# A change to a kernel

A Trainium2 kernel in raw Bass. Each change is traced through the code before it is run; then its result is given, and at the end why.

## The inputs

From the reference program:

~~~python
kernel_name = 'mk_flamingo_gated_d1_seqx_r4_48e99e'
~~~

The reference program's inputs, by name, type and shape:

~~~text
x: float32 [4, 1024, 256]
ctx_1024: float32 [4, 77, 256]
_lenS2: int32 [4]
g_xattn: float32 [1]
g_ffn: float32 [1]
L0_xattn_W: float32 [256, 256]
L0_xattn_b: float32 [256]
L0_ffn_router_w: float32 [8, 256]
L0_ffn_w_gate: float32 [8, 512, 256]
L0_ffn_w_up: float32 [8, 512, 256]
L0_ffn_w_down: float32 [8, 256, 512]
~~~

## The kernel

This version passes the check below. Parts that the changes do not touch are left out, as marked.

~~~python
import concourse.bass as bass
from concourse import mybir
from contextlib import ExitStack
F32 = mybir.dt.float32
F32R = mybir.dt.float32r
F16 = mybir.dt.float16
BF16 = mybir.dt.bfloat16
I32 = mybir.dt.int32
U32 = mybir.dt.uint32
ALU = mybir.AluOpType
ACT = mybir.ActivationFunctionType
AX = mybir.AxisListType
P = 128
BATCH, SEQ, D = 4, 1024, 256
CTX = 77
NE, HID, TOPK = 8, 512, 2
N = BATCH * SEQ
DC, HC = D // P, HID // P
G = 4
GROUPS = N // (G * P)
NT = N // P
QT = SEQ // P
KR = 96
# ... lines 24 to 44 stand in the diff
def moe_flamingo(nc, x, xT, ctx_rows, ctxT, lens, g_x, g_f, w_rows, wT, b_row, b_col, router, weights, out):
    xn_rows = nc.dram_tensor("xn_rows", (N + P, ROW), F32, kind="Internal").ap()
    es = ExitStack()
    with es:
        def sb(name, shape, dt=F32, stack=es):
            return stack.enter_context(nc.sbuf_tensor(name, shape, dt))
        def pb(name, shape, stack):
            return stack.enter_context(nc.psum_tensor(name, shape, F32))
        def sem(name):
# ... lines 54 to 95 stand in the diff
        ones_row = sb("ones_row", [1, CTX], F32, a)
        kst = sb("kst", [KR, BATCH, 6], F32, a)
        kmv = sb("kmv", [KR, BATCH, 2], F32, a)
        lens_i = sb("lens_i", [G, BATCH], I32, a)
        lens_f = sb("lens_f", [G, BATCH], F32, a)
        graw = sb("graw", [P, 2], F32, a)
        kpos = sb("kpos", [G, G, KR], F32, a)
        tri = sb("tri", [P, P], BF16, a)
# ... lines 104 to 110 stand in the diff
        ssq = sb("ssq", [P, 2, G], F32, a)
        mv = sb("mv", [P, G, 2], F32, a)
        mx = sb("mx", [P, 2, G], F32, a)
# ... lines 114 to 143 left out
        rank = sb("rank", [P, UNITS], I32, a)
        low_i = sb("low_i", [P, CU], I32, a)
        low = sb("low", [P, UNITS], F32, a)
        high = sb("high", [P, UNITS], I32, a)
        starts = sb("starts", [P, UNITS, NE], F32, a)
        first = sb("first", [P, UNITS], F32, a)
        col = sb("col", [P, UNITS], F32, a)
        sign = sb("sign", [P, TILES], F32, a)
# ... lines 152 to 184 stand in the diff
        lens_loaded = sem("lens_loaded")
        gates_loaded = sem("gates_loaded")
        values_loaded = sem("values_loaded")
        pool_consts = sem("pool_consts")
# ... lines 189 to 195 left out
        wr_ready = sem("wr_ready")
        wr_copied = sem("wr_copied")
        vw_ready = sem("vw_ready")
# ... lines 199 to 206 stand in the diff
        negmean_ready = sem("negmean_ready")
        ssq_ready = sem("ssq_ready")
        var_ready = sem("var_ready")
# ... lines 210 to 230 left out
        counts_ready = sem("counts_ready")
        tile_hot = sem("tile_hot")
        list_ready = sem("list_ready")
# ... lines 234 to 253 stand in the diff
        xT_loaded = [sem(f"xT_loaded{i}") for i in range(2)]
# ... lines 255 to 275 stand in the diff
        def _(sp):
            x_v = x.rearrange("(n p) d -> p n d", p=P)
            out_v = out[0:N, :].rearrange("(n p) d -> p n d", p=P)
            xn_v = xn_rows[0:N, :].rearrange("(n p) d -> p n d", p=P)
            xT_v = xT.rearrange("(c p) n -> p c n", p=P)
            def load_x(g):
                sp.dma_start(xg[:, slot_of(g):slot_of(g) + G], x_v[:, g * G:(g + 1) * G, :]
# ... lines 283 to 291 stand in the diff
            sp.wait_ge(kr_zeroed, 1)
            sp.dma_start(kr[0:CTX, :, :], ctx_rows.rearrange("b k d -> k b d")).then_inc(keys_loaded, 16)
            sp.dma_start(kr[CTX:CTX + NE, :, :], router.unsqueeze(1).to_broadcast([NE, BATCH, D])
# ... lines 295 to 299 left out
            sp.wait_ge(scores_ready, 1)
            load_xT(2)
            load_x(2)
            sp.wait_ge(ssq_ready, 1)
            load_x(3)
            for k in range(GROUPS):
                if k + 3 < GROUPS:
                    sp.wait_ge(scores_ready, k + 2)
                    load_xT(k + 3)
                sp.wait_ge(attn_used, k + 1)
                sp.dma_start(out_v[:, k * G:(k + 1) * G, :], xg[:, slot_of(k):slot_of(k) + G]
                             ).then_inc(x2_stored[k % 2], 16)
                if k > 0:
                    store_xn(k - 1)
                if k + 4 < GROUPS:
                    if k > 0:
# ... lines 316 to 343 stand in the diff
            gp = nc.gpsimd
            exact = dict(allow_small_or_imprecise_dtypes=True)
            gp.memset(ones[:], 1.0).then_inc(ones_ready, 1)
            gp.memset(ident[:], 1.0)
            gp.memset(krT[:, :, :, CTX + NE:KR], 1.0)
            gp.memset(kpos[:], -1.0)
            gp.memset(one8[:], 1.0).then_inc(pool_consts, 1)
            pool.wait_ge(pool_consts, 1)
            gp.affine_select(out=ident[:], in_=ident[:], pattern=[[-1, P]], compare_op=ALU.is_equal,
                             fill=0.0, base=0, channel_multiplier=1).then_inc(pool_consts, 1)
# ... lines 354 to 357 left out
            gp.affine_select(out=kpos[:], in_=kpos[:], pattern=[[-1, G], [0, KR]], compare_op=ALU.is_equal,
                             fill=-1.0, base=0, channel_multiplier=1).then_inc(mask_steps, 1)
            pool.wait_ge(lens_loaded, 16)
            gp.tensor_copy(lens_f[:], lens_i[:]).then_inc(pool_consts, 1)
            pool.wait_ge(pool_consts, 3)
            pool.wait_ge(mask_steps, 2)
            for b in range(BATCH):
                gp.tensor_scalar(krow[:, b], kpos[:].rearrange("p t k -> p (t k)"), lens_f[:, b:b + 1], MASKED,
                                 ALU.is_ge, ALU.mult)
                gp.tensor_scalar(qrow[:, b], qpos[:], lens_f[:, b:b + 1], None, ALU.is_ge).then_inc(masks_ready, 1)
            gp.memset(tri[:], 1.0)
            gp.memset(carry[:, 0], 0.0)
            gp.memset(pad_tile[:], 0.0).then_inc(pool_consts, 1)
            pool.wait_ge(pool_consts, 4)
            gp.affine_select(out=tri[:], in_=tri[:], pattern=[[1, P]], compare_op=ALU.is_gt,
                             fill=0.0, base=0, channel_multiplier=-1)
            gp.iota(code[:, 0:NT // 2], [[P, NT // 2]], base=1, channel_multiplier=1, **exact)
            gp.iota(code[:, NT // 2:NT], [[-P, NT // 2]], base=-1, channel_multiplier=-1, **exact)
# ... lines 376 to 384 stand in the diff
            done = [0]
            def step(ins):
                done[0] += 1
                ins.then_inc(pool_steps, 1)
                pool.wait_ge(pool_steps, done[0])
# ... lines 390 to 399 left out
            def normed_rows(k):
                q = k % 2
                pool.wait_ge(bias2_ready, k + 1)
                if k >= 2:
                    pool.wait_ge(xn_stored[q], 16 * (k // 2))
# ... lines 405 to 407 left out
            def routed(k):
                q = k % 2
                pool.wait_ge(chosen, k + 1)
                gp.tensor_tensor(picks[:, k], oh[:, k, 0], oh[:, k, 1], ALU.add).then_inc(picks_ready, 1)
                pool.wait_ge(gap_exp_ready, k + 1)
                gp.tensor_scalar(ed1[:], ed[:, q], 1.0, None, ALU.add).then_inc(gap_sum_ready, 1)
# ... lines 414 to 418 left out
                gp.tensor_tensor(carry[:, k + 1], carry[:, k], npicks[:], ALU.add).then_inc(carry_ready, 1)
            def weighed(k):
# ... lines 421 to 425 left out
                step(gp.tensor_tensor(cw[:], oh[:, k], wk[:].unsqueeze(3).to_broadcast(both), ALU.mult))
                gp.tensor_tensor(pay[:, q, :, CW:ROW], cw[:, 0], cw[:, 1], ALU.add).then_inc(rows_ready, 1)
            scaled_exp(0)
            scaled_exp(1)
            for k in range(GROUPS):
                if k + 2 < GROUPS:
                    scaled_exp(k + 2)
# ... lines 433 to 449 stand in the diff
                pool.wait_ge(x2_stored[r], 16 * GROUPS // 2)
# ... lines 451 to 462 stand in the diff
                act.dma_start(dst, src).then_inc(done, 16)
            load(lens_i[:], lens.to_broadcast([G, BATCH]), lens_loaded)
            load(graw[:, 0:1], g_x.to_broadcast([P, 1]), gates_loaded)
            load(graw[:, 1:2], g_f.to_broadcast([P, 1]), gates_loaded)
            load(w_sb[:], w_rows.rearrange("(c p) d -> p c d", p=P), values_loaded)
            load(bcol[:], b_col, values_loaded)
            load(wT_sb[:, :, 0:D], wT.rearrange("(c p) d -> p c d", p=P), values_loaded)
# ... lines 470 to 481 left out
            nc.scalar.copy(wT_sb[:, :, D:OW], ET[:, 0:DC * NE].rearrange("p (c k) -> p c k", c=DC)).then_inc(wr_copied, 1)
# ... lines 483 to 502 left out
            def copy_expT(g):
                act.wait_ge(expT_ready, g + 1)
                nc.scalar.copy(eT[:], ET[0:CTX, :]).then_inc(expT_copied, 1)
            def exp_gap(k):
                act.wait_ge(gap_ready, k + 1)
                nc.scalar.activation(ed[:, k % 2], dl[:], ACT.Exp, scale=float(D) ** 0.5).then_inc(gap_exp_ready, 1)
# ... lines 509 to 513 left out
            for b in range(BATCH):
                act.wait_ge(vw_ready, b + 1)
                nc.scalar.copy(vw[:, b], O[0:CTX, b, 0:OW]).then_inc(vw_copied, 1)
# ... lines 517 to 520 left out
            for k in range(GROUPS):
                inverse_sqrt(k + 2)
                if k + 2 < GROUPS:
                    exponentials(k + 2)
                exp_gap(k)
                if k + 3 < GROUPS:
# ... lines 527 to 592 stand in the diff
            tt, ts, stt = v.tensor_tensor, v.tensor_scalar, v.scalar_tensor_tensor
            both = [P, TOPK, G, NE]
            def per_expert(a):
                return a.unsqueeze(2).to_broadcast([P, G, NE])
# ... lines 597 to 609 left out
            for b in range(BATCH):
                ts(kr[:, b], kr[:, b], kmv[:, b, 0:1], None, ALU.subtract).then_inc(keys_centred, 1)
            dve.wait_ge(pool_consts, 5)
            steps = [0]
            def mark(ins):
                steps[0] += 1
                ins.then_inc(dve_steps, 1)
                return steps[0]
            def after(step):
                dve.wait_ge(dve_steps, step)
            def by_tile(g):
                return S[:, g % 2, 0:G * KR].rearrange("p (t k) -> p t k", t=G)
            def negated_means(g):
                dve.wait_ge(scores_ready, g + 1)
                ts(negmean[:, g % 2], by_tile(g)[:, :, CTX + NE], -1.0 / D, None, ALU.mult).then_inc(negmean_ready, 1)
# ... lines 625 to 637 left out
            def negated_maxima(g):
                q = g % 2
                stt(out=nb[:, q], in0=mx[:, q], scalar=-1.0, in1=rt[:, q, 0:G],
                    op0=ALU.mult, op1=ALU.mult).then_inc(negmax_ready, 1)
# ... lines 642 to 647 left out
            def own_ranks(k):
                dve.wait_ge(ranks_ready, k + 1)
                at = k % 2 * RANKS
# ... lines 651 to 685 left out
            for k in range(GROUPS):
# ... lines 687 to 689 left out
                at = slot_of(k)
# ... lines 691 to 694 left out
                tt(out=lg1[:], in0=O[:, :, D:OW], in1=sr[:, q], op=ALU.add).then_inc(attn_used, 1)
# ... lines 696 to 710 left out
                ts(ve[:, q, G:2 * G], mv[:, :, 1], EPS, float(D), ALU.add, ALU.mult).then_inc(var_ready, 1)
# ... lines 712 to 725 left out
                stt(out=nmr2[:, q], in0=mv[:, :, 0], scalar=-1.0, in1=rstd2[:, q],
                    op0=ALU.mult, op1=ALU.mult).then_inc(bias2_ready, 1)
                after(largest)
                tt(out=dl[:], in0=m8[:, :, 1], in1=m8[:, :, 0], op=ALU.subtract).then_inc(gap_ready, 1)
# ... lines 730 to 735 left out
                tt(out=oh[:, k], in0=iota_e[:].unsqueeze(1).unsqueeze(1).to_broadcast(both),
                   in1=mi[:, :, 0:TOPK].rearrange("p t e -> p e t").unsqueeze(3).to_broadcast(both),
                   op=ALU.is_equal).then_inc(chosen, 1)
# ... lines 739 to 750 left out
            last_group = GROUPS - 1
# ... lines 752 to 754 left out
            dve.wait_ge(chosen, GROUPS)
            ranked = unit_ranks(last_group, own_ranks(last_group))
# ... lines 757 to 767 stand in the diff
            after(begun)
            after(mark(tt(out=starts[:], in0=oh[:].rearrange("p g c t e -> p (g c t) e"),
                          in1=start[:].unsqueeze(1).to_broadcast([P, UNITS, NE]), op=ALU.mult)))
# ... lines 771 to 792 stand in the diff
            empty = mark(ts(none[:], listed, 0.0, pad_row[:], ALU.is_equal, ALU.mult))
            after(upper)
            sized = mark(stt(out=size[:], in0=sign[:], scalar=1.0, in1=listed, op0=ALU.add, op1=ALU.mult))
            after(empty)
            shifted = mark(stt(out=shift[:], in0=sign[:], scalar=-float(N // 4), in1=none[:], op0=ALU.mult, op1=ALU.add))
# ... lines 798 to 852 stand in the diff
            def keep_busy(bank, count):
                cols = bank.shape[-1] // P
                for _ in range(count):
                    mm(bank, ones[:], ones[:].unsqueeze(1).to_broadcast([P, cols, P]), start=True, stop=True)
            pe.wait_ge(ones_ready, 1)
            keep_busy(O[:, G - 1], 28)
            pe.wait_ge(pool_consts, 2)
# ... lines 860 to 865 left out
            pe.wait_ge(krT_copied, BATCH)
            def scores(g):
# ... lines 868 to 872 left out
                at = g * G * P % SEQ // G
# ... lines 874 to 892 left out
            for b in range(BATCH):
# ... lines 894 to 896 left out
                mm(O[0:CTX, b, 0:OW], ones_row[:], brow[:], start=False, stop=True).then_inc(vw_ready, 1)
# ... lines 898 to 908 left out
            def ranks(k):
                pe.wait_ge(picks_ready, k + 1)
                at = k % 2 * RANKS
# ... lines 912 to 916 left out
                mm(to, tri[:], picks[:, k], start=False, stop=True).then_inc(ranks_ready, 1)
            transpose_exp(0)
            pe.wait_ge(vw_copied, BATCH)
# ... lines 920 to 922 left out
            for k in range(GROUPS):
# ... lines 924 to 930 left out
                if k + 3 < GROUPS:
                    scores(k + 3)
                if k + 2 < GROUPS:
                    transpose_exp(k + 2)
            pe.wait_ge(carry_ready, GROUPS)
# ... lines 936 to 1014 stand in the diff
    import concourse.bacc as bacc
    from concourse.bass_utils import run_bass_kernel_spmd
    rows = np.asarray(x).reshape(N, D)
# ... lines 1018 to 1023 left out
    gate, up, down = (by_chunk(np.asarray(w).transpose(0, 2, 1)) for w in (L0_ffn_w_gate, L0_ffn_w_up, L0_ffn_w_down))
    weights = np.concatenate([np.stack([gate, up], axis=3).reshape(NE, P, HALVES, DOWN),
# ... lines 1026 to 1044 left out
~~~

## The check

Each version is built for the chip and then run in the instruction-level simulator with its race detector on. The run must end, and the outputs must be finite and agree with the reference within bounds. A version can fail by a data race, a semaphore race, a deadlock, NaN or inf, wrong values, a read of memory that it has not written, or a refusal by the build. The simulator fills memory that was never written with NaN and refuses most reads of bytes that still belong to an earlier tile. The race detector takes semaphore waits and drains, with what follows from them, as order. Queue order serves between TensorE's matmuls and transposes, except in the row-tile case below; on another engine it does not order a compute instruction's write after an earlier compute instruction's read, whatever the distance. It also counts as data races, when nothing orders them, two engines on one PSUM bank and 32-partition quadrant, reads included; two matmuls from different row tiles of one tiling mode into one bank and quadrant; and two Pool instructions in which different Q7 cores both read or both write the same 16 partitions, the cores being counted from each operand's start partition. A wait on an engine's compute instruction covers its earlier compute instructions. Most reads of SBUF or PSUM bytes last written under another tensor's name are refused, padding included.

## Change 1, to the kernel above

~~~diff
--- before.py
+++ after.py
@@ -24,21 +24,21 @@
 OW = D + NE
 EPS = 1e-5
 MASKED = -float(2 ** 100)
-TILES = (TOPK * N - NE) // P + NE
-TW = TILES + 1
+PT = 2 * P
+PAIRS = (TOPK * N - NE) // PT + NE
+LEAST = TOPK * N // PT
+TILES = 2 * PAIRS
 UNITS = TOPK * NT
 CU = TOPK * G
+CHUNK = 2 * CU
 ROW = D + NE
 CW = D
-XR = 8
-AHEAD = 6
-TURNS = (TILES - 2) // XR
-HALF_CODE = N // 2
+XR = 4
+AHEAD = 3
 DOWN = 2 * HID
 HALVES, HW = DC, DOWN + HC // DC * D
-CUTS = 4
-PIECE = HALVES * HW // CUTS
-EARLY, LATE = 3, 3
+HALF = HID // 2
+DW = HC // DC * D
 XS = 5
 RANKS = G * NE
 COUNTS, LIST = 2 * RANKS, P
@@ -54,42 +54,24 @@
             return es.enter_context(nc.semaphore(name))
         ident = sb("ident", [P, P])
         gates = sb("gates", [P, 2])
-        tile_expert = sb("tile_expert", [1, TILES], I32)
-        skewed = sb("skewed", [1, 1], I32)
-        tiles_used = sb("tiles_used", [1, 1], I32)
+        pair_expert = sb("pair_expert", [1, PAIRS], I32)
+        pairs_used = sb("pairs_used", [1, 1], I32)
         pad_tile = sb("pad_tile", [P, ROW])
         idx = sb("idx", [P, TILES], I32)
-        lo = ExitStack()
-        raw = [sb(f"raw{h}", [P, NE, HW], F32, lo) for h in range(HALVES)]
-        lo.close()
-        first_half = ExitStack()
-        sb("raw0_before", [P, (NE - LATE) * HW], F32, first_half)
-        qrow = sb("qrow", [G, BATCH, SEQ // G], BF16, first_half)
-        qpos = sb("qpos", [G, SEQ // G], F16, first_half)
-        krow = sb("krow", [G, BATCH, G * KR], BF16, first_half)
-        squares = sb("squares", [P, G, D], F32, first_half)
-        brow = sb("brow", [1, OW], F32, first_half)
-        first_half.close()
-        second_half = ExitStack()
-        sb("raw1_before", [P, (2 * NE - LATE) * HW], F32, second_half)
-        xTg = sb("xTg", [P, 2, DC, G * P], F32, second_half)
-        ex = sb("ex", [P, 2, G, CTX], F32, second_half)
-        exn = sb("exn", [P, 2, G, CTX], F32, second_half)
-        ctxT_sb = sb("ctxT_sb", [P, DC, BATCH * CTX], F32, second_half)
-        wT_sb = sb("wT_sb", [P, DC, OW], F32, second_half)
-        second_half.close()
-        w_low = [sb(f"w_low{h}", [P, NE * HW], F32R) for h in range(HALVES)]
-        li = ExitStack()
-        sb("first_experts", [P, EARLY * HW], F32, li)
-        at_low = sb("at_low", [P, UNITS, P], F16, li)
-        at_tile = sb("at_tile", [P, UNITS, TW], F16, li)
-        li.close()
-        w_high0 = sb("w_high0", [P, NE * HW], F32R)
+        raw = sb("raw", [P, NE, HALVES * HW])
         a = ExitStack()
+        xTg = sb("xTg", [P, 2, DC, G * P], F32, a)
+        ex = sb("ex", [P, 2, G, CTX], F32, a)
+        exn = sb("exn", [P, 2, G, CTX], F32, a)
+        ctxT_sb = sb("ctxT_sb", [P, DC, BATCH * CTX], F32, a)
+        wT_sb = sb("wT_sb", [P, DC, OW], F32, a)
+        qrow = sb("qrow", [G, BATCH, SEQ // G], BF16, a)
+        qpos = sb("qpos", [G, SEQ // G], F16, a)
+        krow = sb("krow", [G, BATCH, G * KR], BF16, a)
+        squares = sb("squares", [P, G, D], F32, a)
+        brow = sb("brow", [1, OW], F32, a)
         kr = sb("kr", [KR, BATCH, D], F32, a)
         w_sb = sb("w_sb", [P, DC, D], F32, a)
-        xg = sb("xg", [P, XS * G, D], F32, a)
-        pay = sb("pay", [P, 2, G, ROW], F32, a)
         vw = sb("vw", [CTX, BATCH, OW], F32, a)
         krT = sb("krT", [P, BATCH, DC, KR], F32, a)
         bcol = sb("bcol", [P, DC], F32, a)
@@ -104,7 +86,7 @@
         ones = sb("ones", [P, P], BF16, a)
         iota_e = sb("iota_e", [P, NE], F32, a)
         iota_p = sb("iota_p", [P, P], F16, a)
-        iota_t = sb("iota_t", [P, TW], F16, a)
+        iota_t = sb("iota_t", [P, TILES], F16, a)
         code = sb("code", [P, NT], F32, a)
         pad_row = sb("pad_row", [P, 1], F32, a)
         negmean = sb("negmean", [P, 2, G], F32, a)
@@ -152,33 +134,34 @@
         size = sb("size", [P, TILES], F32, a)
         none = sb("none", [P, TILES], F32, a)
         shift = sb("shift", [P, TILES], F32, a)
-        need = sb("need", [1, NE], F32, a)
-        skew_f = sb("skew_f", [1, 1], F32, a)
-        soon = sb("soon", [1, NE], F32, a)
-        J = sb("J", [1, TILES], F32, a)
+        J = sb("J", [1, PAIRS], F32, a)
         nti = sb("nti", [P, NE], I32, a)
         nts = sb("nts", [P, NE], I32, a)
         ntf = sb("ntf", [P, NE], F32, a)
         cum = sb("cum", [P, NE], F32, a)
         start = sb("start", [P, NE], F32, a)
         one8 = sb("one8", [P, NE], F32, a)
-        past = sb("past", [1, TILES, NE], F32, a)
-        tex = sb("tex", [1, TILES], F32, a)
+        past = sb("past", [1, PAIRS, NE], F32, a)
+        tex = sb("tex", [1, PAIRS], F32, a)
+        xg = sb("xg", [P, XS * G, D], F32, a)
+        pay = sb("pay", [P, 2, G, ROW], F32, a)
+        at_low = sb("at_low", [P, UNITS, P], F16, a)
+        at_tile = sb("at_tile", [P, UNITS, TILES], F16, a)
         S = pb("S", [P, 2, 512], a)
         ET = pb("ET", [P, 512], a)
         L = pb("L", [P, 512], a)
         O = pb("O", [P, G, 512], a)
         a.close()
-        w_high = [w_high0, sb("w_high1", [P, NE * HW], F32R)]
-        xt = sb("xt", [P, XR, ROW])
-        xtT = sb("xtT", [P, 2, 2, D], F32R)
-        hid = sb("hid", [P, HID])
-        hT = sb("hT", [P, 2, HID], F32R)
+        xt = sb("xt", [P, 2 * XR, ROW])
+        xtT = sb("xtT", [P, 2, 2, DC, PT], F32R)
+        gu = sb("gu", [P, 2, 2, DC, 2, HALF], F32R)
+        dn = sb("dn", [P, 2, 2, DC, DW], F32R)
+        hid = sb("hid", [P, 2, 2, PT])
+        hT = sb("hT", [P, 2, HC, PT], F32R)
         y = sb("y", [P, 2, D])
-        XT = pb("XT", [P, 2, 512], es)
-        GT = pb("GT", [P, 512], es)
-        UP = pb("UP", [P, 512], es)
-        HT = pb("HT", [P, 512], es)
+        XT = pb("XT", [P, DC, PT], es)
+        GT = pb("GT", [P, 2, 512], es)
+        UP = pb("UP", [P, 2, 512], es)
         Y = pb("Y", [P, 2, 512], es)
         kr_zeroed = sem("kr_zeroed")
         keys_loaded = sem("keys_loaded")
@@ -199,8 +182,6 @@
         vw_copied = sem("vw_copied")
         gates_ready = sem("gates_ready")
         raw_loaded = sem("raw_loaded")
-        raw_next = sem("raw_next")
-        raw_late = sem("raw_late")
         dve_steps = sem("dve_steps")
         pool_steps = sem("pool_steps")
         scores_ready = sem("scores_ready")
@@ -234,20 +215,22 @@
         idx_ready = sem("idx_ready")
         tables_ready = sem("tables_ready")
         pads_stored = sem("pads_stored")
-        tileT_ready = sem("tileT_ready")
-        tile_high = sem("tile_high")
-        tile_low = sem("tile_low")
+        xT_ready = sem("xT_ready")
+        x_high = sem("x_high")
+        x_low = sem("x_low")
+        gu_high = [sem(f"gu_high{q}") for q in range(2)]
+        gu_low = [sem(f"gu_low{q}") for q in range(2)]
+        dn_high = sem("dn_high")
+        dn_low = sem("dn_low")
         gate_ready = sem("gate_ready")
         silu_ready = sem("silu_ready")
         up_ready = sem("up_ready")
-        hidden_ready = sem("hidden_ready")
-        hiddenT_ready = sem("hiddenT_ready")
-        hidden_high = sem("hidden_high")
-        hidden_low = sem("hidden_low")
+        hid_ready = sem("hid_ready")
+        hid_high = sem("hid_high")
+        hid_low = sem("hid_low")
         down_ready = sem("down_ready")
         y_ready = sem("y_ready")
         y_added = sem("y_added")
-        weight_high = sem("weight_high")
         passed_sp = sem("passed_sp")
         passed_act = sem("passed_act")
         x_loaded = [sem(f"x_loaded{i}") for i in range(3)]
@@ -255,21 +238,29 @@
         x2_stored = [sem(f"x2_stored{i}") for i in range(2)]
         xn_stored = [sem(f"xn_stored{i}") for i in range(2)]
         tile_loaded = [sem(f"tile_loaded{i}") for i in range(XR)]
-        RAW_LATE0 = 16 * HALVES * 2
+        SILU0 = HID0 = LOW0 = DOWN0 = Y_READY0 = 2
         Y_ADDED0 = 16 * 2
         KEYS, GATES, VALUES = 16 * 2, 16 * 2, 16 * 5
         def slot_of(g):
             return g % XS * G
         def rows(g, t):
             return xg[:, slot_of(g) + t]
-        def last_tiles(eng, tile):
-            used = eng.value_load(tiles_used[:], min_val=TOPK * N // P, max_val=TILES)
-            def rest(j):
-                if j < TILES:
+        def gate_up_of(e, q):
+            return raw[:, bass.ds(e, 1), :].rearrange("p e (h n) -> p (e h) n", h=HALVES)[:, :, 0:DOWN].rearrange(
+                "p h (w n) -> p h w n", w=2)[:, :, :, q * HALF:(q + 1) * HALF]
+        def down_of(e):
+            return raw[:, bass.ds(e, 1), :].rearrange("p e (h n) -> p (e h) n", h=HALVES)[:, :, DOWN:HW]
+        def each_pair(eng, turn):
+            with eng.Fori(0, LEAST // XR) as i:
+                carried = None
+                for s in range(XR):
+                    carried = turn(XR * i + s, s, i, carried)
+            used = eng.value_load(pairs_used[:], min_val=LEAST, max_val=PAIRS)
+            def rest(j, carried):
+                if j < PAIRS:
                     with eng.If(used > j):
-                        tile(j)
-                        rest(j + 1)
-            rest(TURNS * XR)
+                        rest(j + 1, turn(j, j % XR, j // XR, carried, PAIRS - 1 - j))
+            rest(LEAST, None)
             return used
         block = es.enter_context(nc.Block())
         @block.sync
@@ -283,9 +274,10 @@
                              ).then_inc(x_loaded[g % 3], 16)
             def load_xT(g):
                 sp.dma_start(xTg[:, g % 2], xT_v[:, :, g * G * P:(g + 1) * G * P]).then_inc(xT_loaded[g % 2], 16)
-            def load_weights(e, done):
-                for h in range(HALVES):
-                    sp.dma_start(raw[h][:, e, :], weights[e, :, h]).then_inc(done, 16)
+            def load_weights(e):
+                if e > 0:
+                    sp.wait_ge(raw_loaded, 16 * e)
+                sp.dma_start(raw[:, e], weights[e].rearrange("p h n -> p (h n)")).then_inc(raw_loaded, 16)
             def store_xn(g):
                 sp.wait_ge(rows_ready, g + 1)
                 sp.dma_start(xn_v[:, g * G:(g + 1) * G, :], pay[:, g % 2]).then_inc(xn_stored[g % 2], 16)
@@ -316,28 +308,21 @@
                         sp.wait_ge(x2_stored[(k - 1) % 2], 16 * ((k - 1) // 2 + 1))
                     sp.wait_ge(ssq_ready, k + 2)
                     load_x(k + 4)
-                if k >= GROUPS - EARLY:
-                    load_weights(k - (GROUPS - EARLY), raw_loaded if k == GROUPS - EARLY else raw_next)
+                if GROUPS // 2 <= k < GROUPS - 1:
+                    load_weights(k - GROUPS // 2)
             store_xn(GROUPS - 1)
-            sp.sem_inc(raw_late, RAW_LATE0)
-            load_weights(EARLY, raw_late)
-            load_weights(EARLY + 1, raw_late)
+            for e in range(GROUPS // 2 - 1, NE):
+                load_weights(e)
+            sp.sem_inc(silu_ready, SILU0)
+            sp.sem_inc(hid_ready, HID0)
+            sp.sem_inc(hid_low, LOW0)
+            sp.sem_inc(down_ready, DOWN0)
+            sp.sem_inc(y_ready, Y_READY0)
             sp.wait_ge(tables_ready, 1)
-            is_skewed = sp.value_load(skewed[:], min_val=0, max_val=1)
-            with sp.If(is_skewed == 1):
-                for e in range(EARLY + 2, NE):
-                    load_weights(e, raw_late)
-            sp.wait_ge(y_added, 16 * (XR + 1) + Y_ADDED0)
-            with sp.If(is_skewed == 0):
-                load_weights(EARLY + 2, raw_late)
-                load_weights(EARLY + 3, raw_late)
-            sp.wait_ge(y_added, 16 * (2 * XR + 1) + Y_ADDED0)
-            with sp.If(is_skewed == 0):
-                load_weights(EARLY + 4, raw_late)
             for s in range(XR):
-                sp.wait_ge(tile_loaded[s], 16 * ((TILES - 1 - s) // XR + 1))
-            used = sp.value_load(tiles_used[:], min_val=TOPK * N // P, max_val=TILES)
-            sp.wait_ge(y_added, 16 * used + Y_ADDED0)
+                sp.wait_ge(tile_loaded[s], 32 * ((PAIRS - 1 - s) // XR + 1))
+            used = sp.value_load(pairs_used[:], min_val=LEAST, max_val=PAIRS)
+            sp.wait_ge(y_added, 32 * used + Y_ADDED0)
             sp.sem_inc(passed_sp)
         @block.gpsimd
         def _(pool):
@@ -376,9 +361,8 @@
             gp.iota(pad_row[:], [[1, 1]], base=N + 1, channel_multiplier=1, **exact)
             gp.iota(iota_e[:], [[1, NE]], base=0, channel_multiplier=0, **exact)
             gp.iota(iota_p[:], [[1, P]], base=0, channel_multiplier=0, **exact)
-            gp.iota(iota_t[:], [[1, TW]], base=0, channel_multiplier=0, **exact)
-            gp.iota(J[:], [[1, TILES]], base=0, channel_multiplier=0, **exact)
-            gp.iota(need[:], [[CUTS, NE]], base=2, channel_multiplier=0, **exact).then_inc(pool_consts, 1)
+            gp.iota(iota_t[:], [[1, TILES]], base=0, channel_multiplier=0, **exact)
+            gp.iota(J[:], [[2, PAIRS]], base=0, channel_multiplier=0, **exact).then_inc(pool_consts, 1)
             gp.dma_start(xn_rows[N:N + P, :], pad_tile[:]).then_inc(pads_stored, 16)
             gp.dma_start(out[N:N + P, :], pad_tile[:, 0:D]).then_inc(y_added, Y_ADDED0)
             pool.wait_ge(gates_ready, 1)
@@ -433,17 +417,19 @@
                 routed(k)
                 normed_rows(k)
                 weighed(k)
-            def gather(j):
-                if j >= XR:
-                    pool.wait_ge(y_ready, j - XR + 1)
-                gp.indirect_dma_start(out=xt[:, j % XR, :], out_offset=None, in_=xn_rows,
-                                      in_offset=bass.IndirectOffsetOnAxis(ap=idx[:, j:j + 1], axis=0)
-                                      ).then_inc(tile_loaded[j % XR], 16)
-            def add(j):
-                pool.wait_ge(y_ready, j + 1)
-                pool.wait_ge(y_added, 16 * j + Y_ADDED0)
-                gp.indirect_dma_start(out=out, out_offset=bass.IndirectOffsetOnAxis(ap=idx[:, j:j + 1], axis=0),
-                                      in_=y[:, j % 2, :], in_offset=None, compute_op=ALU.add).then_inc(y_added, 16)
+            def gather(j, t):
+                s = j % XR
+                if j >= XR and t == 0:
+                    pool.wait_ge(y_ready, 2 * (j - XR) + 2 + Y_READY0)
+                gp.indirect_dma_start(out=xt[:, 2 * s + t, :], out_offset=None, in_=xn_rows,
+                                      in_offset=bass.IndirectOffsetOnAxis(ap=idx[:, 2 * j + t:2 * j + t + 1], axis=0)
+                                      ).then_inc(tile_loaded[s], 16)
+            def add(j, t):
+                pool.wait_ge(y_added, 16 * (2 * j + t) + Y_ADDED0)
+                pool.wait_ge(y_ready, 2 * j + t + 1 + Y_READY0)
+                gp.indirect_dma_start(
+                    out=out, out_offset=bass.IndirectOffsetOnAxis(ap=idx[:, 2 * j + t:2 * j + t + 1], axis=0),
+                    in_=y[:, t, :], in_offset=None, compute_op=ALU.add).then_inc(y_added, 16)
             pool.wait_ge(pads_stored, 16)
             for r in range(2):
                 pool.wait_ge(xn_stored[r], 16 * GROUPS // 2)
@@ -451,12 +437,23 @@
             pool.wait_ge(y_added, Y_ADDED0)
             pool.wait_ge(idx_ready, 1)
             for j in range(AHEAD):
-                gather(j)
-            for j in range(TURNS * XR):
-                add(j)
-                gather(j + AHEAD)
-            gather(TILES - 1)
-            last_tiles(pool, add)
+                for t in range(2):
+                    gather(j, t)
+            for j in range(LEAST):
+                for t in range(2):
+                    add(j, t)
+                    gather(j + AHEAD, t)
+            for j in range(LEAST + AHEAD, PAIRS):
+                for t in range(2):
+                    gather(j, t)
+            used = pool.value_load(pairs_used[:], min_val=LEAST, max_val=PAIRS)
+            def rest(j):
+                if j < PAIRS:
+                    with pool.If(used > j):
+                        for t in range(2):
+                            add(j, t)
+                        rest(j + 1)
+            rest(LEAST)
         @block.scalar
         def _(act):
             def load(dst, src, done):
@@ -527,66 +524,59 @@
                     sum_squares(k + 3)
                 if k + 2 < GROUPS:
                     copy_expT(k + 2)
-            def cut_high(e, h, at, size):
-                return nc.scalar.copy(w_high[h][:, bass.ds(e * HW + at, size)],
-                                      raw[h][:, bass.ds(e, 1), at:at + size].rearrange("p e n -> p (e n)"))
-            def cut_all_high(e):
-                for h in range(HALVES):
-                    last = cut_high(e, h, 0, HW)
-                last.then_inc(weight_high, 1)
-            act.wait_ge(raw_loaded, 16 * HALVES)
-            cut_all_high(0)
-            act.wait_ge(raw_next, 16 * HALVES * (EARLY - 1))
-            def tile_highs(j, s):
-                act.wait_ge(tileT_ready, j + 1)
-                nc.scalar.copy(xtT[:, s % 2, 0], XT[:, s % 2, 0:D]).then_inc(tile_high, 1)
-            def silu(j, s):
-                act.wait_ge(gate_ready, j + 1)
-                nc.scalar.activation(hid[:], GT[:], ACT.Silu).then_inc(silu_ready, 1)
-            def hidden_highs(j):
-                act.wait_ge(hiddenT_ready, j + 1)
-                nc.scalar.copy(hT[:, 0], HT[:]).then_inc(hidden_high, 1)
+            def weights_of(j):
+                return act.value_load(pair_expert[0:1, bass.ds(j, 1)], min_val=0, max_val=NE - 1)
+            def cut_gate_up(j, e, q):
+                act.wait_ge(up_ready, 2 * j + q - 1)
+                nc.scalar.copy(gu[:, 0, q], gate_up_of(e, q)).then_inc(gu_high[q], 1)
+            def cut_down(j, e, b):
+                act.wait_ge(down_ready, 2 * j - 2 + DOWN0)
+                nc.scalar.copy(dn[:, 0, b], down_of(e)).then_inc(dn_high, 1)
+            def tile_highs(j, b):
+                act.wait_ge(xT_ready, j + 1)
+                nc.scalar.copy(xtT[:, b, 0], XT[:]).then_inc(x_high, 1)
+            def silu(j, q):
+                act.wait_ge(gate_ready, 2 * j + q + 1)
+                act.wait_ge(hid_low, 2 * j + q - 1 + LOW0)
+                nc.scalar.activation(hid[:, q].rearrange("p h t -> p (h t)"), GT[:, q], ACT.Silu).then_inc(silu_ready, 1)
+            def hid_highs(j, q):
+                act.wait_ge(hid_ready, 2 * j + q + 1 + HID0)
+                nc.scalar.copy(hT[:, 0, 2 * q:2 * q + 2], hid[:, q]).then_inc(hid_high, 1)
             def weigh(j, s, e):
-                act.wait_ge(down_ready, j + 1)
-                act.wait_ge(y_added, 16 * (j - 1) + Y_ADDED0)
-                nc.scalar.mul(y[:, s % 2], Y[:, s % 2, 0:D], xt[:, s, bass.ds(e + CW, 1)]).then_inc(y_ready, 1)
+                for t in range(2):
+                    act.wait_ge(y_added, 32 * j + 16 * t - 16 + Y_ADDED0)
+                    act.wait_ge(down_ready, 2 * j + t + 1 + DOWN0)
+                    nc.scalar.mul(y[:, t], Y[:, t, 0:D], xt[:, 2 * s + t, bass.ds(e + CW, 1)]).then_inc(y_ready, 1)
             act.wait_ge(tables_ready, 1)
-            is_skewed = act.value_load(skewed[:], min_val=0, max_val=1)
-            with act.If(is_skewed == 1):
-                act.wait_ge(raw_late, 16 * HALVES * (NE - EARLY) + RAW_LATE0)
-                act.wait_ge(idx_ready, 1)
-                for r in range(2):
-                    act.wait_ge(xn_stored[r], 16 * GROUPS // 2)
-                    act.wait_ge(x2_stored[r], 16 * GROUPS // 2)
-                for e in range(1, NE):
-                    cut_all_high(e)
+            e = act.value_load(pair_expert[0:1, 0:1], min_val=0, max_val=NE - 1)
+            act.wait_ge(raw_loaded, 16 * e + 16)
+            act.sem_inc(passed_act)
+            for q in range(2):
+                nc.scalar.copy(gu[:, 0, q], gate_up_of(e, q)).then_inc(gu_high[q], 1)
+            nc.scalar.copy(dn[:, 0, 0], down_of(e)).then_inc(dn_high, 1)
             tile_highs(0, 0)
             tile_highs(1, 1)
             silu(0, 0)
-            def turn(j, s, after=2, piece_of=None):
-                hidden_highs(j)
-                e = act.value_load(tile_expert[0:1, bass.ds(j, 1)], min_val=0, max_val=NE - 1)
-                if after > 0:
-                    silu(j + 1, s + 1)
-                if after > 1:
-                    tile_highs(j + 2, s + 2)
-                if piece_of is not None:
-                    with act.If(is_skewed == 0):
-                        at = s % CUTS * PIECE
-                        cut_high(piece_of, at // HW, at % HW, PIECE).then_inc(weight_high, 1)
+            def turn(j, s, i, e=None, behind=2):
+                if e is None:
+                    e = weights_of(j)
+                e1 = None
+                if behind > 0:
+                    e1 = weights_of(j + 1)
+                    act.wait_ge(raw_loaded, 16 * e1 + 16)
+                    cut_gate_up(j + 1, e1, 0)
+                hid_highs(j, 0)
+                silu(j, 1)
+                if behind > 1:
+                    tile_highs(j + 2, s % 2)
+                hid_highs(j, 1)
+                if behind > 0:
+                    silu(j + 1, 0)
+                    cut_gate_up(j + 1, e1, 1)
+                    cut_down(j + 1, e1, (s + 1) % 2)
                 weigh(j, s, e)
-            with act.Fori(0, NE // 2 - 1) as i:
-                act.wait_ge(raw_late, 16 * HALVES * 2 * i + RAW_LATE0)
-                act.sem_inc(passed_act)
-                for s in range(XR):
-                    turn(XR * i + s, s, piece_of=2 * i + 1 + s // CUTS)
-            act.wait_ge(raw_late, 16 * HALVES * (NE - EARLY) + RAW_LATE0)
-            for s in range(XR):
-                turn(XR * (NE // 2 - 1) + s, s, piece_of=NE - 1 if s < CUTS else None)
-            with act.Fori(NE // 2, TURNS) as i:
-                for s in range(XR):
-                    turn(XR * i + s, s)
-            last_tiles(act, lambda j: turn(j, j % XR, TILES - 1 - j))
+                return e1
+            each_pair(act, turn)
         @block.vector
         def _(dve):
             v = nc.vector
@@ -757,11 +747,11 @@
             placed = low_places(last_group, low_bits(last_group, ranked))
             high_bits = mark(v.tensor_single_scalar(high[:], rank[:], P.bit_length() - 1, ALU.logical_shift_right))
             dve.wait_ge(counts_ready, 1)
-            counted = mark(ts(nti[:], L[:, COUNTS:COUNTS + NE], float(P - 1), None, ALU.add))
+            counted = mark(ts(nti[:], L[:, COUNTS:COUNTS + NE], float(PT - 1), None, ALU.add))
             after(placed)
             at_lows(last_group)
             after(counted)
-            after(mark(v.tensor_single_scalar(nts[:], nti[:], P.bit_length() - 1, ALU.logical_shift_right)))
+            after(mark(ts(nts[:], nti[:], PT.bit_length() - 1, 1, ALU.logical_shift_right, ALU.logical_shift_left)))
             after(mark(v.tensor_copy(ntf[:], nts[:])))
             after(mark(v.tensor_tensor_scan(cum[:], one8[:], ntf[:], 0.0, ALU.mult, ALU.add)))
             begun = mark(tt(out=start[:], in0=cum[:], in1=ntf[:], op=ALU.subtract))
@@ -771,22 +761,10 @@
             after(mark(v.tensor_reduce(first[:], starts[:], axis=AX.X, op=ALU.add)))
             after(high_bits)
             after(mark(tt(out=col[:], in0=first[:], in1=high[:], op=ALU.add)))
-            for u in range(UNITS):
-                last = ts(at_tile[:, u], iota_t[:], col[:, u:u + 1], None, ALU.is_equal)
-                if u % CU == CU - 1:
-                    last.then_inc(tile_hot, 1)
-            passed = mark(tt(out=past[:], in0=J[:].unsqueeze(2).to_broadcast([1, TILES, NE]),
-                             in1=cum[0:1, :].unsqueeze(1).to_broadcast([1, TILES, NE]), op=ALU.is_ge))
-            early = mark(tt(out=soon[:], in0=start[0:1, :], in1=need[:], op=ALU.is_lt))
-            after(passed)
-            owner = mark(v.tensor_reduce(tex[:], past[:], axis=AX.X, op=ALU.add))
-            after(early)
-            any_early = mark(v.tensor_reduce(skew_f[:], soon[0:1, 1:NE], axis=AX.X, op=ALU.max))
-            v.tensor_copy(tiles_used[:], cum[0:1, NE - 1:NE])
-            after(owner)
-            ts(tile_expert[:], tex[:], float(NE - 1), None, ALU.min)
-            after(any_early)
-            v.tensor_copy(skewed[:], skew_f[:]).then_inc(tables_ready, 1)
+            for c in range(0, UNITS, CHUNK):
+                tt(out=at_tile[:, c:c + CHUNK], in0=iota_t[:].unsqueeze(1).to_broadcast([P, CHUNK, TILES]),
+                   in1=col[:, c:c + CHUNK].unsqueeze(2).to_broadcast([P, CHUNK, TILES]),
+                   op=ALU.is_equal).then_inc(tile_hot, 1)
             dve.wait_ge(list_ready, 1)
             listed = L[:, LIST:LIST + TILES]
             upper = mark(ts(sign[:], listed, 0.0, -2.0, ALU.is_lt, ALU.mult))
@@ -798,55 +776,53 @@
             after(sized)
             after(shifted)
             stt(out=idx[:], in0=size[:], scalar=-1.0, in1=shift[:], op0=ALU.add, op1=ALU.add).then_inc(idx_ready, 1)
-            def cut_low(e, h, at, size):
-                return tt(out=w_low[h][:, bass.ds(e * HW + at, size)],
-                          in0=raw[h][:, bass.ds(e, 1), at:at + size].rearrange("p e n -> p (e n)"),
-                          in1=w_high[h][:, bass.ds(e * HW + at, size)].bitcast(F32), op=ALU.subtract)
-            def cut_all_low(e):
-                dve.wait_ge(weight_high, e + 1)
-                for h in range(HALVES):
-                    cut_low(e, h, 0, HW)
-            cut_all_low(0)
-            def tile_lows(j, s):
-                dve.wait_ge(tile_high, j + 1)
-                tt(out=xtT[:, s % 2, 1], in0=XT[:, s % 2, 0:D], in1=xtT[:, s % 2, 0].bitcast(F32),
-                   op=ALU.subtract).then_inc(tile_low, 1)
-            def gate_up(j, s):
-                dve.wait_ge(up_ready, j + 1)
-                tt(out=hid[:], in0=hid[:], in1=UP[:], op=ALU.mult).then_inc(hidden_ready, 1)
-            def hidden_lows(j):
-                dve.wait_ge(hidden_high, j + 1)
-                tt(out=hT[:, 1], in0=HT[:], in1=hT[:, 0].bitcast(F32), op=ALU.subtract).then_inc(hidden_low, 1)
-            is_skewed = dve.value_load(skewed[:], min_val=0, max_val=1)
-            with dve.If(is_skewed == 1):
-                for e in range(1, NE):
-                    cut_all_low(e)
+            after(mark(tt(out=past[:], in0=J[:].unsqueeze(2).to_broadcast([1, PAIRS, NE]),
+                          in1=cum[0:1, :].unsqueeze(1).to_broadcast([1, PAIRS, NE]), op=ALU.is_ge)))
+            after(mark(v.tensor_reduce(tex[:], past[:], axis=AX.X, op=ALU.add)))
+            ts(pairs_used[:], cum[0:1, NE - 1:NE], 0.5, None, ALU.mult)
+            ts(pair_expert[:], tex[:], float(NE - 1), None, ALU.min).then_inc(tables_ready, 1)
+            dve.wait_ge(tables_ready, 1)
+            def low_of(out, whole, high):
+                return tt(out=out, in0=whole, in1=high.bitcast(F32), op=ALU.subtract)
+            def weights_of(j):
+                return dve.value_load(pair_expert[0:1, bass.ds(j, 1)], min_val=0, max_val=NE - 1)
+            def cut_gate_up(j, e, q):
+                dve.wait_ge(gu_high[q], j + 1)
+                low_of(gu[:, 1, q], gate_up_of(e, q), gu[:, 0, q]).then_inc(gu_low[q], 1)
+            def cut_down(j, e, b):
+                dve.wait_ge(dn_high, j + 1)
+                low_of(dn[:, 1, b], down_of(e), dn[:, 0, b]).then_inc(dn_low, 1)
+            def tile_lows(j, b):
+                dve.wait_ge(x_high, j + 1)
+                low_of(xtT[:, b, 1], XT[:], xtT[:, b, 0]).then_inc(x_low, 1)
+            def gate_up(j, q):
+                dve.wait_ge(silu_ready, 2 * j + q + 1 + SILU0)
+                dve.wait_ge(up_ready, 2 * j + q + 1)
+                wide = hid[:, q].rearrange("p h t -> p (h t)")
+                tt(out=wide, in0=wide, in1=UP[:, q], op=ALU.mult).then_inc(hid_ready, 1)
+            def hid_lows(j, q):
+                dve.wait_ge(hid_high, 2 * j + q + 1)
+                low_of(hT[:, 1, 2 * q:2 * q + 2], hid[:, q], hT[:, 0, 2 * q:2 * q + 2]).then_inc(hid_low, 1)
+            e = dve.value_load(pair_expert[0:1, 0:1], min_val=0, max_val=NE - 1)
+            cut_gate_up(0, e, 0)
             tile_lows(0, 0)
+            cut_gate_up(0, e, 1)
             tile_lows(1, 1)
-            dve.wait_ge(silu_ready, 1)
-            gate_up(0, 0)
-            def turn(j, s, after=2, piece_of=None):
-                hidden_lows(j)
-                if after > 1:
-                    tile_lows(j + 2, s + 2)
-                if after == 1:
-                    dve.wait_ge(silu_ready, j + 2)
-                if after > 0:
-                    gate_up(j + 1, s + 1)
-                if piece_of is not None:
-                    with dve.If(is_skewed == 0):
-                        dve.wait_ge(weight_high, j + 2)
-                        at = s % CUTS * PIECE
-                        cut_low(piece_of, at // HW, at % HW, PIECE)
-            with dve.Fori(0, NE // 2 - 1) as i:
-                for s in range(XR):
-                    turn(XR * i + s, s, piece_of=2 * i + 1 + s // CUTS)
-            for s in range(XR):
-                turn(XR * (NE // 2 - 1) + s, s, piece_of=NE - 1 if s < CUTS else None)
-            with dve.Fori(NE // 2, TURNS) as i:
-                for s in range(XR):
-                    turn(XR * i + s, s)
-            last_tiles(dve, lambda j: turn(j, j % XR, TILES - 1 - j))
+            cut_down(0, e, 0)
+            def turn(j, s, i, e=None, behind=2):
+                gate_up(j, 0)
+                if behind > 0:
+                    e1 = weights_of(j + 1)
+                    cut_gate_up(j + 1, e1, 0)
+                hid_lows(j, 0)
+                gate_up(j, 1)
+                if behind > 1:
+                    tile_lows(j + 2, s % 2)
+                hid_lows(j, 1)
+                if behind > 0:
+                    cut_gate_up(j + 1, e1, 1)
+                    cut_down(j + 1, e1, (s + 1) % 2)
+            each_pair(dve, turn)
         @block.tensor
         def _(pe):
             mm = nc.tensor.matmul
@@ -936,79 +912,70 @@
             mm(L[:, COUNTS:COUNTS + NE], ones[:], carry[:, GROUPS], start=True, stop=True).then_inc(counts_ready, 1)
             ranks(GROUPS - 1)
             pe.wait_ge(low_ready, GROUPS)
-            for k in range(GROUPS):
-                pe.wait_ge(tile_hot, k + 1)
-                for u in range(k * CU, (k + 1) * CU):
-                    last = mm(L[:, LIST:LIST + TW], at_low[:, u], at_tile[:, u], start=(u == 0), stop=(u == UNITS - 1))
+            for c in range(UNITS // CHUNK):
+                pe.wait_ge(tile_hot, c + 1)
+                for u in range(c * CHUNK, (c + 1) * CHUNK):
+                    last = mm(L[:, LIST:LIST + TILES], at_low[:, u], at_tile[:, u], start=(u == 0), stop=(u == UNITS - 1))
             last.then_inc(list_ready, 1)
             keep_busy(O[:, G - 1], 16)
-            def expert(j):
-                return pe.value_load(tile_expert[0:1, bass.ds(j, 1)], min_val=0, max_val=NE - 1)
-            def transpose_tile(s):
+            def transpose_pair(j, s, i):
+                pe.wait_ge(tile_loaded[s], 32 * (i + 1))
+                pe.wait_ge(x_low, j)
+                for t in range(2):
+                    for c in range(DC):
+                        last = nc.tensor.transpose(XT[:, c, t * P:(t + 1) * P], xt[:, 2 * s + t, c * P:(c + 1) * P], ident[:])
+                last.then_inc(xT_ready, 1)
+            HI_LO = ((0, 0), (0, 1), (1, 0))
+            def first_layer(bank, b, q, w):
+                for h in range(2):
+                    for c in range(DC):
+                        for n, (px, pw) in enumerate(HI_LO):
+                            last = mm(bank[:, h * PT:(h + 1) * PT], gu[:, pw, q, c, w, h * P:(h + 1) * P], xtT[:, b, px, c],
+                                      start=(c == 0 and n == 0), stop=(c == DC - 1 and n == 2))
+                return last
+            def gate(j, b, q):
+                pe.wait_ge(gu_low[q], j + 1)
+                pe.wait_ge(silu_ready, 2 * j + q - 1 + SILU0)
+                first_layer(GT[:, q], b, q, 0).then_inc(gate_ready, 1)
+            def up(j, b, q):
+                pe.wait_ge(hid_ready, 2 * j + q - 1 + HID0)
+                first_layer(UP[:, q], b, q, 1).then_inc(up_ready, 1)
+            def down(j, b):
+                pe.wait_ge(dn_low, j + 1)
+                pe.wait_ge(y_ready, 2 * j + Y_READY0)
+                for q in range(2):
+                    pe.wait_ge(hid_low, 2 * j + q + 1 + LOW0)
+                    for t in range(2):
+                        for c in range(2):
+                            for px, pw in HI_LO:
+                                last = mm(Y[:, t, 0:D], hT[:, px, 2 * q + c, t * P:(t + 1) * P],
+                                          dn[:, pw, b, q, c * D:(c + 1) * D],
+                                          start=(q == 0 and c == 0 and px == 0 and pw == 0),
+                                          stop=(q == 1 and c == 1 and px == 1))
+                        if q == 1:
+                            last.then_inc(down_ready, 1)
+            pe.wait_ge(tile_loaded[0], 32)
+            for t in range(2):
                 for c in range(DC):
-                    last = nc.tensor.transpose(XT[:, s % 2, c * P:(c + 1) * P], xt[:, s % XR, c * P:(c + 1) * P], ident[:])
-                last.then_inc(tileT_ready, 1)
-            parts = (w_high, w_low)
-            HI_LO = ((0, 0), (0, 1), (1, 0))
-            def first_layer(bank, s, e, k):
-                for c in range(DC):
-                    for n, (px, pw) in enumerate(HI_LO):
-                        last = mm(bank[:], xtT[:, s % 2, px, c * P:(c + 1) * P],
-                                  parts[pw][c][:, bass.ds(e * HW + k * HID, HID)],
-                                  start=(c == 0 and n == 0), stop=(c == DC - 1 and n == 2))
-                return last
-            def gate(j, s, e):
-                pe.wait_ge(tile_low, j + 1)
-                first_layer(GT, s, e, 0).then_inc(gate_ready, 1)
-            def up(j, s, e):
-                first_layer(UP, s, e, 1).then_inc(up_ready, 1)
-            def transpose_hidden(j, s):
-                pe.wait_ge(hidden_ready, j + 1)
-                for c in range(HC):
-                    last = nc.tensor.transpose(HT[:, c * P:(c + 1) * P], hid[:, c * P:(c + 1) * P], ident[:])
-                last.then_inc(hiddenT_ready, 1)
-            def down(j, s, e):
-                pe.wait_ge(hidden_low, j + 1)
-                for px in range(2):
-                    for c in range(HC):
-                        for pw in range(2 - px):
-                            last = mm(Y[:, s % 2, 0:D], hT[:, px, c * P:(c + 1) * P],
-                                      parts[pw][c // (HC // DC)][:, bass.ds(e * HW + DOWN + c % (HC // DC) * D, D)],
-                                      start=(px == 0 and c == 0 and pw == 0), stop=(px == 1 and c == HC - 1))
-                last.then_inc(down_ready, 1)
-            def turn(j, s, turns, e=None, e1=None, after=2):
-                e2 = None
-                transpose_hidden(j, s)
-                if after > 0:
-                    if e1 is None:
-                        e1 = expert(j + 1)
-                    gate(j + 1, s + 1, e1)
-                if after > 1:
-                    pe.wait_ge(tile_loaded[(s + 2) % XR], 16 * (turns + 1 + (s + 2) // XR))
-                    transpose_tile(s + 2)
-                if after > 0:
-                    up(j + 1, s + 1, e1)
-                if after > 1:
-                    e2 = expert(j + 2)
-                if e is None:
-                    e = expert(j)
-                down(j, s, e)
-                return e1, e2
-            pe.wait_ge(tables_ready, 1)
-            e = expert(0)
-            for j in range(2):
-                pe.wait_ge(tile_loaded[j], 16)
-                transpose_tile(j)
-            gate(0, 0, e)
-            up(0, 0, e)
-            with pe.Fori(0, TURNS) as i:
-                e, e1 = None, None
-                for s in range(XR):
-                    e, e1 = turn(XR * i + s, s, i, e, e1)
-            known = [None, None]
-            def tile(j):
-                known[:] = turn(j, j % XR, TURNS, *known, TILES - 1 - j)
-            last_tiles(pe, tile)
+                    last = nc.tensor.transpose(XT[:, c, t * P:(t + 1) * P], xt[:, t, c * P:(c + 1) * P], ident[:])
+            last.then_inc(xT_ready, 1)
+            pe.wait_ge(x_low, 1)
+            gate(0, 0, 0)
+            transpose_pair(1, 1, 0)
+            up(0, 0, 0)
+            def turn(j, s, i, none=None, behind=2):
+                b = s % 2
+                gate(j, b, 1)
+                up(j, b, 1)
+                if behind > 1:
+                    transpose_pair(j + 2, (s + 2) % XR, i + (s + 2) // XR)
+                if behind > 0:
+                    pe.wait_ge(x_low, j + 2)
+                    gate(j + 1, 1 - b, 0)
+                down(j, b)
+                if behind > 0:
+                    up(j + 1, 1 - b, 0)
+            each_pair(pe, turn)
 def kernel(x, ctx_1024, _lenS2, g_xattn, g_ffn, L0_xattn_W, L0_xattn_b, L0_ffn_router_w, L0_ffn_w_gate,
            L0_ffn_w_up, L0_ffn_w_down):
     import numpy as np
~~~

### Trace

1. Hunks in order.
- Constants: PT=256, PAIRS=(4096-8)//256+8=23, LEAST=16, TILES=46, CHUNK=16, XR=4, AHEAD=3, HALF=256, DW=512.
- SBUF: `raw` becomes a permanent [P, 8, 3072]. The overlay stacks vanish, and their small tensors move to the head of stack `a`. `xg`, `pay`, `at_low` and `at_tile` move to its tail. After `a.close()`, `xt`, `xtT`, `gu`, `dn`, `hid`, `hT` and `y` are placed.
- PSUM: XT is 1 bank; GT, UP and Y are 2 each.
- Semaphores: new x/gu/dn/hid families, with SP preloads of 2.
- SP: one DMA per expert on `raw_loaded`. Pool: two gathers and two adds per pair.
- ACT, DVE, PE: the routed loop works on pairs, and weights are split per pair into `gu` and `dn`.
- DVE tables: even tile counts, `at_tile` built in two chunks, and tables computed after `idx`.

2. Tables. `nti` = count+255. A right shift by 8 then a left shift by 1 gives an even number of 128-row tiles. `cum` ends between 32 and 46, so `pairs_used` is between 16 and 23. J steps by 2, which matches tile units. The list matmul writes L columns 128..173, clear of COUNTS at 64..71. Two chunks of 16 units meet `tile_hot` values 1 and 2. These counts close.

3. Expert loads. SP waits `16*e` before load e, so the increments are serial. The ACT wait `16 * e + 16` therefore means that expert e has landed in full. DVE reads `raw` only behind `gu_high` or `dn_high`. Closed.

4. Loop waits, j=0. `gate(0,0,0)` waits `silu_ready` 1 and SP preloads 2. `silu(0,0)` waits `hid_low` 1, also preloaded. `cut_gate_up(1,e1,0)` waits `up_ready` 1, given by `up(0,0,0)`. `cut_gate_up(1,e1,1)` waits 2, given by `up(0,b,1)`. `gate(1,..,0)` needs `gu_low[0]` 2, which ACT and DVE produce before they need PE's later work. `down(0)` waits `y_ready` 2, preloaded. `weigh` waits `down_ready` 3 and 4. No cycle appears.
Middle trip j=7: `cut_down(8)` waits 16, which is reached by down(6): 2+14. `down(7)` waits `y_ready` 16, which is `weigh(6)`. `dn` bank (7+1)%2=0 was last read by down(6).
Last trip j=22: `behind`=0 suppresses all prefetch.

5. Can `hT` be overwritten while `down(j)` reads it? `hid_highs(j+1,0)` comes after `weigh(j)` on ACT, which waits for both `down_ready` increments of j. DVE's low half follows `hid_high`. `xtT[:, b]` is rewritten for j+2 only after `xT_ready` j+3, whose transposes follow `up(j,b,1)` in PE order. `XT` is rewritten only after `x_low`. Closed.

6. PSUM aliases. S is banks 0-1, ET 2, L 3, O 4-7. Afterwards XT is 0, GT 1-2, UP 3-4, Y 5-6. The final `keep_busy(O[:, G - 1], 16)` writes bank 7, which is unused later. DVE reads of L precede `tables_ready`. The first `up` write to bank 3 follows `x_low`, hence DVE's later work. The banks close.

7. SBUF aliases need bytes. Offsets from the common base, old stack `a`: xTg 8192; ex to 10656; exn to 13120; ctxT_sb to 14352; wT_sb to 16464; qrow to 17488; qpos to 18000; krow to 19536; squares to 23632; brow to 24688; kr to 26736; w_sb to 28784; vw to 30896; krT to 32432. Then bcol 8, ones_row 308, kst 48, kmv 16, lens_i 8, lens_f 8 and graw 8 reach 32836. kpos (4·96·4=1536) reaches 34372 and tri reaches 34628. `ones` is 128 BF16, so it lies at 34628..34884. Rounding each tensor up to 32 bytes shifts this by only a few hundred bytes.
New tensors: xt 8·264·4=8448; xtT 8192 more, to 16640; gu 4096·4=16384, to 33024. `dn[:, 0, 0]` is 2·512·4=4096 bytes, 33024..37120. `ones` lies inside it under either rounding.

8. Who still reads `ones` when `dn[:, 0, 0]` is written? PE's code runs `last.then_inc(list_ready, 1)` and then `keep_busy(O[:, G - 1], 16)`. That helper issues `mm(bank, ones[:], ones[:]...)` sixteen times, with no increment attached.
The writer is ACT: `act.wait_ge(tables_ready, 1)`, `act.wait_ge(raw_loaded, 16 * e + 16)`, two `gu` copies, then `nc.scalar.copy(dn[:, 0, 0], down_of(e))`.
Does either wait cover the sixteen matmuls? `tables_ready` comes from DVE, whose newest PE dependency is `list_ready`. That increment sits on the last list matmul, before `keep_busy`. `raw_loaded` comes from SP DMAs, which wait on nothing PE does after that point. ACT's next PE wait, `xT_ready` in `tile_highs(0, 0)`, is issued after the `dn` copy. So no path orders the `keep_busy` reads before this write.

9. Could the earlier layout explain this line as safe? There `ones` sat under `w_high1`, at roughly 38 KiB into it, in a late expert's slice. On the non-skewed path those pieces were written in turns after ACT had waited on `tileT_ready`, whose transposes follow `keep_busy` in PE order. The change drops that cover for the first `dn` copy. The Trainium skill's overview page says that engines run in parallel and synchronize only through semaphores, so elapsed time is no order.

10. Is a refused read met before the race? Sixteen matmuls of 512 columns take about 3.4 µs warm (216 ns each, per the Trainium skill's TensorE page). Against them stand the DVE chain after `list_ready` and two 1024-element ACT copies of about 1 µs each. The reads probably finish first or nearly so, and the unordered pair is then reported as a race. A refusal under another tensor's name would need `dn` written earlier than that.

11. Remaining aliases. `gu[:, 0]` at 16640..24832 covers qrow through squares and the head of brow, all consumed before the list. `xt` covers xTg and the head of ex, with gathers behind `idx_ready`. `hid` and `y` lie in `xg`'s area, and ACT and Pool follow its stores through `idx_ready` or later waits as far as the printed lines show. Space: 98304 plus about 85 KiB for `a` fits.

12. Weighing. Loop counts, banks and tables hold together. The write of `dn[:, 0, 0]` over `ones`, with PE's sixteen warm-up matmuls unordered against it, exists on every schedule. A refused read is only the less likely face of the same fault. The expected result is a data race in SBUF between PE and ACT.

Verdict before the run: it fails with a data race (chance of passing: 10 in 100).

### Result

The version deadlocked.

~~~text
DeadlockException: Deadlock detected!
simulate(): machine quiescent with 5 timeline(s) still parked — deadlock:
  Core 0: PL waits for ACT, ACT waits for PL.
  The program has branches, so an instruction said to be still to come may never run.
  Core 0: PL is stuck at I-1034 (RegisterMove, just before kernel.py:424): y_ready (Sem168) is 68 and must be >= 70. ACT I-1932 (Activation, kernel.py:549) would add 1, but comes 2 instructions after I-1925, where ACT is stuck; 11 more instructions would add to it.
  Core 0: ACT is stuck at I-1925 (EventSemaphore, just before kernel.py:549): y_added (Sem169) is 1056 and must be >= 1072. PL I-1061 (DMACopy, kernel.py:430) would add 16, but comes 14 instructions after I-1034, where PL is stuck; 13 more instructions would add to it.
  Core 0: DVE is stuck at I-5042 (EventSemaphore, just after kernel.py:786): barrier_Pool_Activation_PE_DVE_SP_release (Sem97) is 0 and must be >= 1. PL I-5047 (EventSemaphore) would add 4, but comes 63 instructions after I-1034, where PL is stuck.
  Core 0: PE is stuck at I-5040 (EventSemaphore, just after kernel.py:951): barrier_Pool_Activation_PE_DVE_SP_release (Sem97) is 0 and must be >= 1. PL I-5047 (EventSemaphore) would add 4, but comes 63 instructions after I-1034, where PL is stuck.
  Core 0: SP is stuck at I-141 (EventSemaphore, just before kernel.py:324): tile_loaded1 (Sem182) is 288 and must be >= 320. PL I-1035 (DMACopy, kernel.py:424) would add 16, but comes 1 instruction after I-1034, where PL is stuck; 1 more instruction would add to it.
~~~

## Trying a fix

With BATCH 4, LEAST is 32 and PAIRS 39. Pool is stuck in `gather(37, 0)`: `y_ready` 2·33+2+2 = 70, so `weigh` of pair 33. ACT's `weigh(33)` needs `y_added` 32·33-16+32 = 1072, the add of tile 64, but Pool's first 32 pairs give only 32+16·64 = 1056. The added loop `for j in range(LEAST + AHEAD, PAIRS)` stands before `rest(LEAST)`, which holds that add. With fewer pairs used, those gathers would wait for weighings that never come. Each tail gather can follow its pair's add, under the same If; moving the loop below `rest` would fail there. SP's fixed `tile_loaded` totals, seen at 288 of 320, must count only the gathers issued.

~~~diff
--- before.py
+++ after.py
@@ -321,6 +321,9 @@
             sp.wait_ge(tables_ready, 1)
             for s in range(XR):
-                sp.wait_ge(tile_loaded[s], 32 * ((PAIRS - 1 - s) // XR + 1))
+                sp.wait_ge(tile_loaded[s], 32 * ((LEAST + AHEAD - 1 - s) // XR + 1))
             used = sp.value_load(pairs_used[:], min_val=LEAST, max_val=PAIRS)
+            for j in range(LEAST, PAIRS - AHEAD):
+                with sp.If(used > j):
+                    sp.wait_ge(tile_loaded[(j + AHEAD) % XR], 32 * ((j + AHEAD) // XR + 1))
             sp.wait_ge(y_added, 32 * used + Y_ADDED0)
             sp.sem_inc(passed_sp)
@@ -444,7 +447,4 @@
                     add(j, t)
                     gather(j + AHEAD, t)
-            for j in range(LEAST + AHEAD, PAIRS):
-                for t in range(2):
-                    gather(j, t)
             used = pool.value_load(pairs_used[:], min_val=LEAST, max_val=PAIRS)
             def rest(j):
@@ -453,4 +453,6 @@
                         for t in range(2):
                             add(j, t)
+                            if j + AHEAD < PAIRS:
+                                gather(j + AHEAD, t)
                         rest(j + 1)
             rest(LEAST)
~~~

Pool now adds pair j before gathering pair j+3, whose slot needs only pair j-1 weighed, so the cycle is gone. With u pairs used, gathers reach u+2 or 38, and PE transposes at most u+1. SP waits for 35 fixed pairs, then pairs 35 to 38 under the same conditions. With BATCH 4, `ones` appears to lie under `dn[:, 1, 0]`, behind `x_high`. A hidden alias race or wrong value remains the main risk; a pass is likely. Chance of passing: 82 in 100.

The patched version passed the check.

The run confirms the cure: the tail gathers follow their pairs' adds, and SP awaits only issued gathers. It gives up fetching pairs 35 to 38 whatever `pairs_used` holds. The check did not test the Pool and SP hunks separately, or show every value of `pairs_used`, and the patched version was not run on a chip.

## Why change 1 failed

A wait holds back everything later in its own queue, so it must not need an increment that depends on that later work. The rule comes from the code's waits and Pool's program order. Before the change only `gather(TILES - 1)`, tile 70 of 71, ran beyond the loop, and its wait for 63 was met by the 64 guaranteed tiles. The same cycle would hang a chip.

The trace in hindsight. Step 4 declared "No cycle appears" after tracing ACT, DVE and PE only. Pool's tail loop was never run, and `gather`'s `y_ready` wait was never set against `weigh`'s `y_added` wait.

Step 1 also assumed N = 2048, although `BATCH` is printed as 4. LEAST is 32, PAIRS 39, TILES 78 and UNITS 64, with four chunks. The error runs on: in step 2 `cum` ends between 64 and 78, `pairs_used` lies between 32 and 39 and the list takes L columns 128 to 205, in step 4 the last trip is j=38, in step 9 the old `ones` sat about 43.6 KiB into `w_high1`, and in step 11 `gu[:, 0]` starts inside `wT_sb` and ends inside `squares`. Step 11 also put all of `hid` in `xg`'s area and stack `a` at about 85 KiB. The printed tensors alone bring the start of `xg` past byte 51,000, while `hid` starts at 49,408, and they bring `a` to about 104 KiB. Step 12 repeated that the loop counts hold together, which the Pool loop disproves. Even the trace's own numbers hang: with 16 and 23, gather 21 waits for 38, which needs `weigh(17)` and therefore `add(16, 0)`.

Steps 7 to 10 and 12 claimed a race on `ones`. With BATCH 4, `ones` lies near byte 44,200 to 44,550. `dn[:, 0, 0]` covers 33,024 to 37,120. The overlap is with `dn[:, 1, 0]`, 41,216 to 45,312, which DVE writes after `tile_lows(1, 1)`. Its `x_high` wait follows ACT's `xT_ready` wait, hence PE's transposes after `keep_busy`. The patched version keeps these lines, and its run reported no race.

To carry over. When unconditional prefetches into a ring buffer run ahead of a conditional tail, compare the number of iterations beyond the guaranteed ones with the ring depth. Check whether each slot-reuse wait needs work that the same queue issues only later, or not at all.
